# A change to a kernel

A Trainium2 kernel in Tile for eight cores. Each change is traced through the code before it is run; then its result is given, and at the end why.

## The inputs

From the reference program:

~~~python
kernel_name = 'mk_seq_preln_d1_jaxref_r4_1f2186'
~~~

The reference program's inputs, by name, type and shape, before any split over the cores:

~~~text
L0_attn_x: bfloat16 [1, 4096, 512]
L0_attn_A_log: bfloat16 [512, 16]
L0_attn_D: bfloat16 [512]
L0_attn_x_proj_w: bfloat16 [160, 512]
L0_attn_dt_proj_w: bfloat16 [512, 128]
L0_attn_dt_proj_b: bfloat16 [512]
L0_ffn_router_logits: bfloat16 [512, 8]
L0_ffn_gating_einsum: bfloat16 [8, 2, 512, 512]
L0_ffn_linear: bfloat16 [8, 512, 512]
L0_ffn_per_expert_scale: bfloat16 [8]
L0_ffn_router_scale: bfloat16 [512]
~~~

## The kernel

This version passes the check below.

~~~python
import concourse.tile as tile
import concourse.bass as bass
from concourse import mybir
F32 = mybir.dt.float32
BF = mybir.dt.bfloat16
OP = mybir.AluOpType
AF = mybir.ActivationFunctionType
AX = mybir.AxisListType
ET = mybir.EngineType
G = [list(range(8))]
MESH = ("core_a", "core_b", "hbm")
CH = [128, 128, 128, 128]
NC = len(CH)
BASE = [8 * sum(CH[:c]) for c in range(NC)]
def input_shard_spec():
    return {
        "L0_attn_A_log": (MESH, None),
        "L0_ffn_gating_einsum": (MESH, None, None, None),
    }
def kernel(tc, ins, outs):
    nc = tc.nc
    x = ins["L0_attn_x"]
    out = outs[0]
    pid = nc.sync.partition_id()
    dld = [nc.dram_tensor(f"dld{c}", [64, 8, n], F32) for c, n in enumerate(CH)]
    bcd = [nc.dram_tensor(f"bcd{c}", [32, 8, n], F32) for c, n in enumerate(CH)]
    rud = [nc.dram_tensor(f"rud{c}", [128, 8, n], BF) for c, n in enumerate(CH)]
    yrd = [nc.dram_tensor(f"yrd{c}", [n, 8, 64], F32) for c, n in enumerate(CH[:-1])]
    ogd = [nc.dram_tensor(f"ogd{c}", [n, 8, 512], BF) for c, n in enumerate(CH)]
    with tc.sbuf_pool(name="w", bufs=1) as W, tc.sbuf_pool(name="sc", bufs=2) as A:
        early_cm = tc.sbuf_pool(name="early", bufs=1)
        E = early_cm.__enter__()
        xb = W.tile([128, NC, 512], BF, name="xb")
        wx = E.tile([128, 512], BF, name="wx")
        wbc = E.tile([32, 512], BF, name="wbc")
        wdt = E.tile([128, 4, 128], BF, name="wdt")
        bt = W.tile([8, 2, 64], BF, name="bt")
        gl = E.tile([128, 8, 512], BF, name="gl")
        dbc = W.tile([128, 512], BF, name="dbc")
        alog = E.tile([8, 128], BF, name="alog")
        rw = E.tile([128, 4, 8], BF, name="rw")
        rs = E.tile([4, 128], BF, name="rs")
        pes = W.tile([128, 8], BF, name="pes")
        def ldx(c):
            n = CH[c]
            nc.sync.dma_start(out=xb[0:n, c, :], in_=x[0, bass.ds(pid * n + BASE[c], n), :])
        nc.scalar.dma_start(out=wx[:], in_=ins["L0_attn_x_proj_w"][0:128, :])
        nc.scalar.dma_start(out=wdt[:], in_=ins["L0_attn_dt_proj_w"].rearrange("(a p) r -> p a r", p=128))
        ldx(0)
        nc.sync.dma_start(out=wbc[:], in_=ins["L0_attn_x_proj_w"][128:160, :])
        for k in range(2):
            nc.sync.dma_start(out=bt[:, k, :], in_=ins["L0_attn_dt_proj_b"].rearrange("(s d) -> s d", s=8))
        nc.sync.dma_start(out=gl[:], in_=ins["L0_ffn_gating_einsum"][0].rearrange("g (a p) f -> p (g a) f", p=128))
        nc.sync.dma_start(out=alog[:], in_=ins["L0_attn_A_log"].rearrange("(j d) n -> j (d n)", j=8))
        nc.sync.dma_start(out=dbc[:], in_=ins["L0_attn_D"][:].partition_broadcast(128))
        for c in range(1, NC):
            ldx(c)
        nc.sync.dma_start(out=rw[:], in_=ins["L0_ffn_router_logits"].rearrange("(a p) e -> p a e", p=128))
        nc.sync.dma_start(out=rs[:], in_=ins["L0_ffn_router_scale"].rearrange("(a p) -> a p", p=128))
        nc.sync.dma_start(out=pes[:], in_=ins["L0_ffn_per_expert_scale"][:].partition_broadcast(128))
        nhalf = W.tile([128, 1], F32, name="nhalf")
        idb = W.tile([128, 128], BF, name="idb")
        idf = W.tile([128, 128], F32, name="idf")
        seld = W.tile([128, 8, 128], BF, name="seld")
        idd = W.tile([128, 2, 128], BF, name="idd")
        sel32 = W.tile([128, 4, 32], F32, name="sel32")
        nc.vector.memset(nhalf[:], -0.5)
        kw = dict(allow_small_or_imprecise_dtypes=True)
        it = E.tile([128, 128], F32, name="it")
        nc.gpsimd.iota(it[:], pattern=[[-1, 128]], base=0, channel_multiplier=1, **kw)
        nc.vector.tensor_scalar(idf[:], it[:], 0.0, None, OP.is_equal)
        nc.vector.tensor_copy(idb[:], idf[:])
        it2 = E.tile([128, 2, 2, 64], F32, name="it2")
        nc.gpsimd.iota(it2[:], pattern=[[-64, 2], [0, 2], [-1, 64]], base=0, channel_multiplier=1, **kw)
        nc.vector.tensor_scalar(idd[:], it2[:].rearrange("p a b c -> p a (b c)"), 0.0, None, OP.is_equal)
        def consts():
            t1 = E.tile([128, 1024], BF, name="t1")
            it3 = E.tile([128, 8, 8, 16], BF, name="it3")
            nc.gpsimd.iota(it3[:], pattern=[[-8, 8], [-1, 8], [0, 16]], base=0, channel_multiplier=1, **kw)
            i3 = it3[:].rearrange("p a b c -> p (a b c)")
            nc.vector.tensor_scalar(t1[:], i3, 0.0, None, OP.is_equal)
            nc.vector.scalar_tensor_tensor(seld[:].rearrange("p a b -> p (a b)"), i3, 64.0, t1[:], OP.is_equal, OP.add)
            it5 = E.tile([128, 4, 32], F32, name="it5")
            t2 = E.tile([128, 128], F32, name="t2")
            nc.gpsimd.iota(it5[:], pattern=[[128, 4], [-16, 32]], base=0, channel_multiplier=1, **kw)
            i5 = it5[:].rearrange("p a b -> p (a b)")
            nc.vector.tensor_scalar(t2[:], i5, 0.0, None, OP.is_ge)
            nc.vector.scalar_tensor_tensor(sel32[:].rearrange("p a b -> p (a b)"), i5, 15.0, t2[:], OP.is_le, OP.mult)
        wxT = W.tile([128, 4, 128], BF, name="wxT")
        wbcT = W.tile([128, 4, 32], BF, name="wbcT")
        wdtT = W.tile([128, 8, 2, 64], BF, name="wdtT")
        asc = W.tile([128, 8], F32, name="asc")
        rwf = W.tile([128, 4, 8], F32, name="rwf")
        wg = W.tile([128, 8, 4, 1024], BF, name="wg")
        hlast = W.tile([128, 8], F32, name="hlast")
        recu0 = A.tile([128, 8, CH[0]], BF, name="recu")
        yrl = W.tile([128, 8, 64], F32, name="yrl")
        shared = [d[:] for d in dld + bcd + rud + yrd + ogd] + [wg[:].rearrange("p r a h -> p (r a h)"), recu0[:].rearrange("p a b -> p (a b)"), yrl[:].rearrange("p a b -> p (a b)")]
        cc_cm = tc.collective(replica_groups=G, shared_outs=shared, sems=5 * NC + 4)
        cc = cc_cm.__enter__()
        sems = list(cc.sems)
        def exchange(dst, src, **kw):
            sem = sems.pop()
            inc = cc.remote_dma_broadcast_einops(dst, src, remote_sem=sem, **kw)
            cc.wait_inc(sem, inc, acquire=[dst])
        A2A = dict(rearrange="R P S F -> S P R F")
        AG = dict(repeat="R p f -> S p R f")
        with tc.psum_pool(name="qps", bufs=1) as Q:
            def bank(tag, shape, dt=F32):
                return Q.tile(shape, dt, name=tag, bufs=2 if tag == "gp" else 1)
            xds, recus, BCs = {}, {}, {}
            def prologue(c):
                n = CH[c]
                st = A.tile([128, 6], F32, name="st")
                mv = A.tile([128, 2], F32, name="mv")
                rstd = A.tile([128, 1], F32, name="rstd")
                xc = xb[0:n, c, :]
                nc.vector.bn_stats(st[0:n], xc)
                nc.vector.bn_aggr(mv[0:n], st[0:n])
                nc.vector.tensor_scalar(rstd[0:n], mv[0:n, 1:2], 1e-5, None, OP.add)
                nc.gpsimd.tensor_tensor(rstd[0:n], rstd[0:n], nhalf[0:n], OP.pow)
                yield 1
                u = A.tile([128, 512], F32, name="u", bufs=1)
                uh = A.tile([128, 512], BF, name="uh", bufs=1)
                ul = A.tile([128, 512], BF, name="ul", bufs=1)
                nc.vector.tensor_scalar(u[0:n], xc, mv[0:n, 0:1], rstd[0:n], OP.subtract, OP.mult)
                nc.scalar.copy(uh[0:n], u[0:n])
                yield 1
                nc.vector.tensor_sub(ul[0:n], u[0:n], uh[0:n])
                uT = A.tile([128, 4, 2, n], BF, name="uT", bufs=1)
                for k, src in enumerate((uh, ul)):
                    tp = bank(("tk", "gp")[c == 0], [128, 4, n], BF)
                    for a in range(4):
                        nc.tensor.transpose(tp[:, a, :], src[0:n, a * 128:(a + 1) * 128], idb[0:n, 0:n])
                    nc.scalar.copy(uT[:, :, k, :], tp[:])
                    if k == 0:
                        yield 1
                xd = A.tile([128, 512], F32, name="xd")
                nc.gpsimd.tensor_mul(xd[0:n], u[0:n], dbc[0:n])
                nc.gpsimd.tensor_add(xd[0:n], xd[0:n], xc)
                xds[c] = xd
                yield 1
                def proj(dst, w):
                    for k in range(2):
                        for a in range(4):
                            nc.tensor.matmul(dst[:], w[:, a, :], uT[:, a, k, :], start=(a + k == 0), stop=(a + k == 4))
                ps_r = bank(("tk", "gp")[c == 0], [128, n])
                proj(ps_r, wxT)
                drh = A.tile([128, n], BF, name="drh", bufs=1)
                drl = A.tile([128, n], BF, name="drl", bufs=1)
                nc.scalar.copy(drh[:], ps_r[:])
                nc.vector.tensor_sub(drl[:], ps_r[:], drh[:])
                ps_b = bank(("tk", "gp")[c == 0], [32, n])
                proj(ps_b, wbcT)
                paybc = A.tile([32, n], F32, name="paybc", bufs=1)
                nc.scalar.copy(paybc[:], ps_b[:])
                exchange(bcd[c][:], paybc[:], **AG)
                yield "exp"
                sp = A.tile([128, 8, n], F32, name="sp", bufs=1)
                payu = A.tile([128, 8, n], BF, name="payu", bufs=1)
                for hf in range(2):
                    ps = bank(("tk", "gp")[c == 0], [128, 4, n])
                    for i in range(4):
                        s = 4 * hf + i
                        nc.tensor.matmul(ps[:, i, :], bt[:].rearrange("p a b -> p (a b)"), idb[0:8, s:s + 1].broadcast_to([8, n]), start=True, stop=False)
                        lw = wdtT[:, s].rearrange("p a b -> p (a b)")
                        nc.tensor.matmul(ps[:, i, :], lw, drh[:], start=False, stop=False)
                        nc.tensor.matmul(ps[:, i, :], lw, drl[:], start=False, stop=True)
                    nc.scalar.activation(sp[:, 4 * hf:4 * hf + 4, :], ps[:], AF.Softplus)
                yield 1
                for hf in range(2):
                    pu = bank(("tk", "gp")[c == 0], [128, 4, n])
                    for i in range(4):
                        s = 4 * hf + i
                        for k in range(2):
                            nc.tensor.matmul(pu[:, i, :], idd[:, s % 2, :], uT[:, s // 2, k, :], start=(k == 0), stop=(k == 1))
                    sl = slice(4 * hf, 4 * hf + 4)
                    nc.vector.tensor_mul(payu[0:64, sl, :], sp[0:64, sl, :], pu[0:64])
                    nc.vector.tensor_mul(sp[64:128, sl, :], sp[64:128, sl, :], pu[64:128])
                    nc.scalar.copy(payu[64:128, sl, :], sp[64:128, sl, :])
                    if hf == 0:
                        exchange(dld[c][:], sp[0:64], **A2A)
                yield 1
                for hf in range(2):
                    sl = slice(4 * hf, 4 * hf + 4)
                    nc.vector.tensor_sub(payu[64:128, sl, :], sp[64:128, sl, :], payu[64:128, sl, :])
                if c == 0:
                    exchange(recu0[:], payu[:], **A2A)
                else:
                    exchange(rud[c][:], payu[:], **A2A)
                yield 4
                ldbc(c)
            def ldbc(c):
                T = 8 * CH[c]
                r = []
                if c == 0:
                    recus[c] = recu0
                else:
                    recus[c] = A.tile([128, 8, CH[c]], BF, name="recu")
                    nc.sync.dma_start(out=recus[c][:], in_=rud[c][:])
                for k in range(2):
                    t = A.tile([128, T], F32, name="Bq" if k == 0 else "Cq")
                    nc.sync.dma_start(out=t[:], in_=bcd[c][16 * k:16 * k + 16].rearrange("p r t -> p (r t)").unsqueeze(0).broadcast_to([8, 16, T]))
                    r.append(t)
                BCs[c] = r
            def wprep():
                tp = bank("gp", [128, 4, 128], BF)
                for a in range(4):
                    nc.tensor.transpose(tp[:, a, :], wx[:, a * 128:(a + 1) * 128], idb[:])
                nc.scalar.copy(wxT[:], tp[:])
                tp = bank("gp", [128, 4, 128], BF)
                for a in range(4):
                    nc.tensor.transpose(tp[:, a, :], wdt[:, a, :], idb[:])
                for k in range(2):
                    nc.vector.tensor_copy(wdtT[:, :, k, :], tp[:].rearrange("p a (s d) -> p (a s) d", s=2))
                tp = bank("up", [128, 4, 32], BF)
                for a in range(4):
                    nc.tensor.transpose(tp[:, a, :], wbc[:, a * 128:(a + 1) * 128], idb[0:32, 0:32])
                nc.scalar.copy(wbcT[:], tp[:])
            def wprep2():
                sm = bank("up", [128, 64], BF)
                nc.tensor.transpose(sm[:, 0:8], alog[:], idb[0:8, 0:8])
                nc.tensor.transpose(sm[:, 32:36], rs[:], idb[0:4, 0:4])
                nc.scalar.activation(asc[:], sm[:, 0:8], AF.Exp)
                nc.vector.tensor_scalar(asc[:], asc[:], -1.0, None, OP.mult)
                rsT = E.tile([128, 4], F32, name="rsT")
                nc.vector.tensor_scalar(rsT[:], sm[:, 32:36], float(512.0 ** -0.5), None, OP.mult)
                for a in range(4):
                    nc.vector.tensor_scalar(rwf[:, a, :], rw[:, a, :], rsT[:, a:a + 1], None, OP.mult)
            wgT = E.tile([128, 4, 1024], BF, name="wgT")
            def wgate(a):
                tpu = Q.tile([128, 2, 512], BF, name="du")
                for m in range(8):
                    nc.tensor.transpose(tpu[:, m // 4, (m % 4) * 128:(m % 4 + 1) * 128], gl[:, m, a * 128:(a + 1) * 128], idb[:])
                nc.vector.tensor_copy(wgT[:, a, :], tpu[:].rearrange("p a b -> p (a b)"))
            def wsend(a):
                exchange(wg[:, :, a, :], wgT[:, a, :], **AG)
            steps = [(c, j) for c in range(NC) for j in range(8)]
            X, Y, DU, yps, yrs = {}, {}, {}, {}, {}
            def ld(s):
                if s >= len(steps):
                    return
                c, j = steps[s]
                T = 8 * CH[c]
                X[s] = A.tile([128, T], F32, name="X", bufs=5)
                nc.sync.dma_start(out=X[s][:], in_=dld[c][8 * j:8 * j + 8].rearrange("p r t -> p (r t)").unsqueeze(1).broadcast_to([8, 16, T]))
            def duB(s):
                if s >= len(steps):
                    return
                c, j = steps[s]
                n = CH[c]
                DU[s] = Q.tile([128, 8 * n], F32, name="du")
                for g in range(2):
                    nc.tensor.matmul(DU[s][:, g * 4 * n:(g + 1) * 4 * n], seld[:, j, :], recus[c][:, 4 * g:4 * g + 4, :], start=True, stop=True)
            def ex(s):
                if s >= len(steps):
                    return
                c, j = steps[s]
                nc.scalar.activation(X[s][:], X[s][:], AF.Exp, scale=asc[:, j:j + 1])
            def db(s):
                if s >= len(steps):
                    return
                c, j = steps[s]
                Y[s] = A.tile([128, 8 * CH[c]], F32, name="Y", bufs=3)
                nc.vector.tensor_mul(Y[s][:], DU[s][:], BCs[c][0][:])
            def sc(s):
                c, j = steps[s]
                T = 8 * CH[c]
                nc.vector.tensor_tensor_scan(Y[s][:], X[s][:], Y[s][:], 0.0 if c == 0 else hlast[:, j:j + 1], OP.mult, OP.add)
            def hl(s):
                if s < 0:
                    return
                c, j = steps[s]
                T = 8 * CH[c]
                if c < NC - 1:
                    nc.scalar.copy(hlast[:, j:j + 1], Y[s][:, T - 1:T])
            def pm(s):
                c, j = steps[s]
                nc.gpsimd.tensor_mul(X[s][:], Y[s][:], BCs[c][1][:])
            def ns(s):
                if s < 0:
                    return
                c, j = steps[s]
                n = CH[c]
                if j == 0:
                    yps[c] = Q.tile([128, 2, 2 * n], F32, name="y")
                for g in range(4):
                    nc.tensor.matmul(yps[c][32 * g:32 * g + 32, j // 4, :], sel32[:, j % 4, :], X[s][:, g * 2 * n:(g + 1) * 2 * n],
                                     start=(j % 4 == 0), stop=(j % 4 == 3), tile_position=(0, 32 * g), skip_group_check=True)
            M = {}
            def post(c):
                n = CH[c]
                ysb = A.tile([128, 2, 2 * n], F32, name="u2T", bufs=1)
                nc.scalar.copy(ysb[:], yps[c][:])
                yield 1
                yT = bank("tk", [128, 2, 2, 128])
                for jh in range(2):
                    for tb in range(2):
                        nc.tensor.transpose(yT[0:n, jh, tb, :], ysb[:, jh, tb * n:(tb + 1) * n], idf[:])
                yt = A.tile([128, 8, 64], F32, name="yt", bufs=1)
                for jh in range(2):
                    nc.scalar.copy(yt[0:n, :, jh * 32:(jh + 1) * 32].rearrange("p (g t) c -> p t g c", t=2),
                                   yT[0:n, jh].rearrange("p t (g c) -> p t g c", g=4))
                if c < NC - 1:
                    yr = A.tile([128, 8, 64], F32, name="yr", bufs=1)
                    exchange(yrd[c][:], yt[0:n], **A2A)
                    yield 3
                    nc.sync.dma_start(out=yr[0:n], in_=yrd[c][:])
                else:
                    yr = yrl
                    exchange(yr[0:n], yt[0:n], **A2A)
                yield 2
                x1 = A.tile([128, 512], F32, name="x1")
                st = A.tile([128, 6], F32, name="st")
                mv = A.tile([128, 2], F32, name="mv")
                rstd = A.tile([128, 1], F32, name="rstd")
                r2 = A.tile([128, 1], F32, name="r2")
                nc.vector.tensor_add(x1[0:n], yr[0:n].rearrange("p a b -> p (a b)"), xds[c][0:n])
                nc.vector.bn_stats(st[0:n], x1[0:n])
                nc.vector.bn_aggr(mv[0:n], st[0:n])
                nc.vector.tensor_scalar(rstd[0:n], mv[0:n, 1:2], 1e-5, None, OP.add)
                nc.gpsimd.tensor_tensor(rstd[0:n], rstd[0:n], nhalf[0:n], OP.pow)
                yield 1
                u2 = A.tile([128, 512], F32, name="u2", bufs=1)
                nc.vector.tensor_scalar(u2[0:n], x1[0:n], mv[0:n, 0:1], rstd[0:n], OP.subtract, OP.mult)
                nc.vector.tensor_mul(r2[0:n], mv[0:n, 1:2], rstd[0:n])
                nc.vector.tensor_mul(r2[0:n], r2[0:n], rstd[0:n])
                nc.vector.tensor_scalar(r2[0:n], r2[0:n], 1e-6, None, OP.add)
                nc.gpsimd.tensor_tensor(r2[0:n], r2[0:n], nhalf[0:n], OP.pow)
                tps = bank("tk", [128, 4, n])
                for a in range(4):
                    nc.tensor.transpose(tps[:, a, :], u2[0:n, a * 128:(a + 1) * 128], idf[0:n, 0:n])
                u2T = A.tile([128, 4, n], F32, name="u2T", bufs=1)
                u2b = A.tile([128, 4, n], BF, name="u2b")
                nc.scalar.copy(u2T[:], tps[:])
                nc.scalar.copy(u2b[:], tps[:])
                yield "exp"
                lps = bank("tk", [128, 8])
                for a in range(4):
                    nc.tensor.matmul(lps[0:n], u2T[:, a, :], rwf[:, a, :], start=(a == 0), stop=(a == 3))
                lg = A.tile([128, 16], F32, name="lg")
                mx = A.tile([128, 8], F32, name="mx")
                nm = A.tile([128, 1], F32, name="nm")
                rep = A.tile([128, 16], F32, name="rep")
                exx = A.tile([128, 8], F32, name="exx")
                wt = A.tile([128, 8], F32, name="wt")
                sm = A.tile([128, 1], F32, name="sm")
                nc.vector.memset(lg[0:n, 8:16], -3e38)
                nc.vector.tensor_scalar(lg[0:n, 0:8], lps[0:n], r2[0:n], None, OP.mult)
                nc.vector.max(mx[0:n], lg[0:n, 0:8])
                nc.vector.tensor_scalar(nm[0:n], mx[0:n, 0:1], -1.0, None, OP.mult)
                nc.vector.memset(mx[0:n, 2:8], -3e38)
                nc.vector.match_replace(rep[0:n], mx[0:n], lg[0:n], 3e38)
                nc.scalar.activation(exx[0:n], lg[0:n, 0:8], AF.Exp, bias=nm[0:n])
                yield 1
                nc.vector.tensor_tensor(wt[0:n], rep[0:n, 0:8], lg[0:n, 0:8], OP.not_equal)
                nc.vector.tensor_mul(wt[0:n], wt[0:n], exx[0:n])
                nc.vector.reduce_sum(sm[0:n], wt[0:n], axis=AX.X)
                nc.vector.reciprocal(sm[0:n], sm[0:n])
                nc.vector.scalar_tensor_tensor(wt[0:n], wt[0:n], sm[0:n], pes[0:n], OP.mult, OP.mult)
                wtp = bank("tk", [8, n])
                nc.tensor.transpose(wtp[:], wt[0:n], idf[0:n, 0:n])
                wT = A.tile([8, n], BF, name="wT", bufs=1)
                nc.vector.tensor_copy(wT[:], wtp[:])
                yield 1
                wb = A.tile([128, 8, n], BF, name="wb")
                for hf in range(2):
                    wbp = bank("tk", [128, 4, n])
                    for i in range(4):
                        e = 4 * hf + i
                        nc.tensor.matmul(wbp[:, i, :], idb[0:8, e:e + 1].broadcast_to([8, 128]), wT[:], start=True, stop=True)
                    nc.scalar.copy(wb[:, 4 * hf:4 * hf + 4, :], wbp[:])
                M[c] = dict(x1=x1, u2b=u2b, wb=wb)
                experts.extend((c, e) for e in range(8))
            experts, GU, ACT_ = [], {}, {}
            def uw(k):
                c, e = k
                m = M[c]
                n = CH[c]
                t = A.tile([128, 4, n], BF, name="u2w", bufs=2)
                nc.gpsimd.tensor_mul(t[:], m["u2b"][:], m["wb"][:, e:e + 1, :].broadcast_to([128, 4, n]))
                m[e] = t
            def gu(k):
                c, e = k
                m = M[c]
                n = CH[c]
                gp = bank("gp", [128, 4, n])
                up = bank("up", [128, 4, n])
                for kk, (dst, src) in enumerate(((gp, m["u2b"]), (up, m[e]))):
                    for h in range(4):
                        for a in range(4):
                            o = kk * 512 + h * 128
                            nc.tensor.matmul(dst[:, h, :], wg[:, e, a, o:o + 128], src[:, a, :], start=(a == 0), stop=(a == 3))
                ub = A.tile([128, 4, n], BF, name="ub")
                nc.scalar.copy(ub[:], up[:])
                GU[k] = (gp, ub)
            def act(k):
                c, e = k
                n = CH[c]
                gp, ub = GU.pop(k)
                ge = A.tile([128, 4, n], BF, name="ge")
                nc.scalar.activation(ge[:], gp[:], AF.Gelu_apprx_tanh)
                ACT_[k] = (ge, ub)
            def mul(k):
                c, e = k
                n = CH[c]
                ge, ub = ACT_.pop(k)
                ac = A.tile([128, 4, n], BF, name="ac")
                nc.vector.tensor_mul(ac[:], ub[:], ge[:])
                ACT_[k] = ac
            def dn(k):
                c, e = k
                n = CH[c]
                ac = ACT_.pop(k)
                if e == 0:
                    M[c]["acc"] = Q.tile([128, 512], F32, name="acc")
                acc = M[c]["acc"]
                for h in range(4):
                    nc.tensor.matmul(acc[0:n], ac[:, h, :], lin[:, e, h, :], start=(e == 0 and h == 0), stop=(e == 7 and h == 3), skip_group_check=True)
                if e == 7:
                    tasks.append(fin(c))
            def fin(c):
                    n = CH[c]
                    acc = M[c]["acc"]
                    ob = A.tile([128, 512], BF, name="ob", bufs=1)
                    nc.vector.tensor_add(ob[0:n], acc[0:n], M[c]["x1"][0:n])
                    exchange(ogd[c][:], ob[0:n], **AG)
                    yield 4
                    nc.sync.dma_start(out=out[0, BASE[c]:BASE[c] + 8 * n, :].rearrange("(r p) f -> p r f", p=n), in_=ogd[c][:])
            p0 = prologue(0)
            next(p0)
            next(p0)
            wprep()
            for _ in p0:
                pass
            consts()
            wprep2()
            for a in range(4):
                wgate(a)
            for s in range(3):
                ld(s)
            man = tc.manual_schedule(engines={ET.PE, ET.Activation, ET.DVE, ET.Pool, ET.SP})
            man.__enter__()
            tasks, idle, done = [], {}, []
            def point(exp=False):
                for t in list(tasks):
                    w = idle.get(id(t), 0)
                    if w == "exp":
                        if not exp:
                            continue
                    elif w > 1:
                        idle[id(t)] = w - 1
                        continue
                    w = next(t, "end")
                    if w == "end":
                        tasks.remove(t)
                        idle.pop(id(t), None)
                        done.append(t)
                    else:
                        idle[id(t)] = w
            ex(0)
            duB(0)
            db(0)
            NS = len(steps)
            pend, cur = [], []
            for s in range(NS):
                even = s % 2 == 0
                if s % 8 == (1 if s >= 8 else 0) and s // 8 + 1 < NC:
                    tasks.append(prologue(s // 8 + 1))
                if even:
                    pend, cur = cur, experts[:2]
                    del experts[:2]
                    for k in cur:
                        if k[1] not in M[k[0]]:
                            uw(k)
                    ex(s + 1)
                    if pend:
                        dn(pend[0])
                elif len(cur) > 1:
                    gu(cur[1])
                point()
                if not even and cur:
                    act(cur[0])
                duB(s + 1)
                ns(s - 1)
                if s % 8 == 0 and s >= 8:
                    tasks.append(post(s // 8 - 1))
                sc(s)
                if even and len(pend) > 1:
                    mul(pend[1])
                hl(s - 1)
                pm(s)
                if even:
                    ex(s + 2)
                point(even)
                db(s + 1)
                if even:
                    if cur:
                        gu(cur[0])
                else:
                    if len(pend) > 1:
                        dn(pend[1])
                    if len(cur) > 1:
                        act(cur[1])
                    if cur:
                        mul(cur[0])
                point()
                if 1 <= s <= 4:
                    wsend(s - 1)
                if s == 5:
                    early_cm.__exit__(None, None, None)
                    lin_cm = tc.sbuf_pool(name="lin", bufs=1, reuse_waits="tile")
                    L = lin_cm.__enter__()
                    lin = L.tile([128, 8, 4, 512], BF, name="lin")
                if 5 <= s <= 12:
                    e = s - 5
                    nc.sync.dma_start(out=lin[:, e], in_=ins["L0_ffn_linear"][e].rearrange("(a p) f -> p a f", p=128))
                ld(s + 3)
            hl(NS - 1)
            ns(NS - 1)
            tasks.append(post(NC - 1))
            if len(pend) > 1 and NS % 2:
                dn(pend[1])
            if len(cur) > 1:
                mul(cur[1])
            prev = cur
            while experts or prev or tasks:
                if experts:
                    k = experts.pop(0)
                    if k[1] not in M[k[0]]:
                        uw(k)
                    gu(k)
                    if experts:
                        uw(experts[0])
                    act(k)
                    mul(k)
                    prev.append(k)
                    if len(prev) > 1:
                        dn(prev.pop(0))
                elif prev:
                    dn(prev.pop(0))
                point(True)
            man.__exit__(None, None, None)
            cc_cm.__exit__(None, None, None)
            lin_cm.__exit__(None, None, None)
~~~

## The check

Each version is built for the chip and then run in the instruction-level simulator with its race detector on. The run must end, and the outputs must be finite and agree with the reference within bounds. A version can fail by a data race, a semaphore race, a deadlock, NaN or inf, wrong values, a read of memory that it has not written, or a refusal by the build. The simulator fills memory that was never written with NaN and refuses most reads of bytes that still belong to an earlier tile. Tile gives a tile its slot at its first write; tiles of one tag take their slots in the order in which the code first writes them, while other ready work may be reordered; a deadlock over slots is found when the kernel is built.

## Change 1, to the kernel above

~~~diff
--- before.py
+++ after.py
@@ -30,7 +30,7 @@
     with tc.sbuf_pool(name="w", bufs=1) as W, tc.sbuf_pool(name="sc", bufs=2) as A:
         early_cm = tc.sbuf_pool(name="early", bufs=1)
         E = early_cm.__enter__()
-        xb = W.tile([128, NC, 512], BF, name="xb")
+        xbs = {}
         wx = E.tile([128, 512], BF, name="wx")
         wbc = E.tile([32, 512], BF, name="wbc")
         wdt = E.tile([128, 4, 128], BF, name="wdt")
@@ -43,18 +43,18 @@
         pes = W.tile([128, 8], BF, name="pes")
         def ldx(c):
             n = CH[c]
-            nc.sync.dma_start(out=xb[0:n, c, :], in_=x[0, bass.ds(pid * n + BASE[c], n), :])
+            xbs[c] = A.tile([128, 512], BF, name="xb")
+            nc.sync.dma_start(out=xbs[c][0:n], in_=x[0, bass.ds(pid * n + BASE[c], n), :])
         nc.scalar.dma_start(out=wx[:], in_=ins["L0_attn_x_proj_w"][0:128, :])
+        nc.scalar.dma_start(out=alog[:], in_=ins["L0_attn_A_log"].rearrange("(j d) n -> j (d n)", j=8))
         nc.scalar.dma_start(out=wdt[:], in_=ins["L0_attn_dt_proj_w"].rearrange("(a p) r -> p a r", p=128))
         ldx(0)
         nc.sync.dma_start(out=wbc[:], in_=ins["L0_attn_x_proj_w"][128:160, :])
         for k in range(2):
             nc.sync.dma_start(out=bt[:, k, :], in_=ins["L0_attn_dt_proj_b"].rearrange("(s d) -> s d", s=8))
         nc.sync.dma_start(out=gl[:], in_=ins["L0_ffn_gating_einsum"][0].rearrange("g (a p) f -> p (g a) f", p=128))
-        nc.sync.dma_start(out=alog[:], in_=ins["L0_attn_A_log"].rearrange("(j d) n -> j (d n)", j=8))
         nc.sync.dma_start(out=dbc[:], in_=ins["L0_attn_D"][:].partition_broadcast(128))
-        for c in range(1, NC):
-            ldx(c)
+        ldx(1)
         nc.sync.dma_start(out=rw[:], in_=ins["L0_ffn_router_logits"].rearrange("(a p) e -> p a e", p=128))
         nc.sync.dma_start(out=rs[:], in_=ins["L0_ffn_router_scale"].rearrange("(a p) -> a p", p=128))
         nc.sync.dma_start(out=pes[:], in_=ins["L0_ffn_per_expert_scale"][:].partition_broadcast(128))
@@ -109,87 +109,114 @@
             def bank(tag, shape, dt=F32):
                 return Q.tile(shape, dt, name=tag, bufs=2 if tag == "gp" else 1)
             xds, recus, BCs = {}, {}, {}
+            sent = set()
             def prologue(c):
                 n = CH[c]
+                early = c < 2
+                def ps(shape, dt=F32):
+                    return bank("gp" if early else "tk", shape, dt)
                 st = A.tile([128, 6], F32, name="st")
                 mv = A.tile([128, 2], F32, name="mv")
                 rstd = A.tile([128, 1], F32, name="rstd")
-                xc = xb[0:n, c, :]
+                xc = xbs[c][0:n]
                 nc.vector.bn_stats(st[0:n], xc)
                 nc.vector.bn_aggr(mv[0:n], st[0:n])
                 nc.vector.tensor_scalar(rstd[0:n], mv[0:n, 1:2], 1e-5, None, OP.add)
+                yield
                 nc.gpsimd.tensor_tensor(rstd[0:n], rstd[0:n], nhalf[0:n], OP.pow)
-                yield 1
+                yield
+                yield "dve"
                 u = A.tile([128, 512], F32, name="u", bufs=1)
                 uh = A.tile([128, 512], BF, name="uh", bufs=1)
                 ul = A.tile([128, 512], BF, name="ul", bufs=1)
                 nc.vector.tensor_scalar(u[0:n], xc, mv[0:n, 0:1], rstd[0:n], OP.subtract, OP.mult)
+                yield
                 nc.scalar.copy(uh[0:n], u[0:n])
-                yield 1
-                nc.vector.tensor_sub(ul[0:n], u[0:n], uh[0:n])
+                yield
                 uT = A.tile([128, 4, 2, n], BF, name="uT", bufs=1)
-                for k, src in enumerate((uh, ul)):
-                    tp = bank(("tk", "gp")[c == 0], [128, 4, n], BF)
+                def tr(k, src):
+                    tp = ps([128, 4, n], BF)
                     for a in range(4):
                         nc.tensor.transpose(tp[:, a, :], src[0:n, a * 128:(a + 1) * 128], idb[0:n, 0:n])
-                    nc.scalar.copy(uT[:, :, k, :], tp[:])
-                    if k == 0:
-                        yield 1
-                xd = A.tile([128, 512], F32, name="xd")
+                    return tp
+                yield "tk"
+                tp = tr(0, uh)
+                yield
+                nc.scalar.copy(uT[:, :, 0, :], tp[:])
+                rel()
+                yield "dve"
+                nc.vector.tensor_sub(ul[0:n], u[0:n], uh[0:n])
+                yield "tk"
+                tp = tr(1, ul)
+                yield
+                nc.scalar.copy(uT[:, :, 1, :], tp[:])
+                rel()
+                xd = A.tile([128, 512], F32, name="xd", bufs=3)
                 nc.gpsimd.tensor_mul(xd[0:n], u[0:n], dbc[0:n])
+                yield
                 nc.gpsimd.tensor_add(xd[0:n], xd[0:n], xc)
                 xds[c] = xd
-                yield 1
                 def proj(dst, w):
                     for k in range(2):
                         for a in range(4):
                             nc.tensor.matmul(dst[:], w[:, a, :], uT[:, a, k, :], start=(a + k == 0), stop=(a + k == 4))
-                ps_r = bank(("tk", "gp")[c == 0], [128, n])
+                yield "tk"
+                ps_r = ps([128, n])
                 proj(ps_r, wxT)
+                yield
                 drh = A.tile([128, n], BF, name="drh", bufs=1)
                 drl = A.tile([128, n], BF, name="drl", bufs=1)
                 nc.scalar.copy(drh[:], ps_r[:])
+                yield "dve"
                 nc.vector.tensor_sub(drl[:], ps_r[:], drh[:])
-                ps_b = bank(("tk", "gp")[c == 0], [32, n])
+                rel()
+                yield "tk"
+                ps_b = ps([32, n])
                 proj(ps_b, wbcT)
+                yield
                 paybc = A.tile([32, n], F32, name="paybc", bufs=1)
                 nc.scalar.copy(paybc[:], ps_b[:])
+                rel()
+                yield
                 exchange(bcd[c][:], paybc[:], **AG)
-                yield "exp"
                 sp = A.tile([128, 8, n], F32, name="sp", bufs=1)
                 payu = A.tile([128, 8, n], BF, name="payu", bufs=1)
                 for hf in range(2):
-                    ps = bank(("tk", "gp")[c == 0], [128, 4, n])
+                    yield "tk"
+                    yield "pre"
+                    p = ps([128, 4, n])
                     for i in range(4):
                         s = 4 * hf + i
-                        nc.tensor.matmul(ps[:, i, :], bt[:].rearrange("p a b -> p (a b)"), idb[0:8, s:s + 1].broadcast_to([8, n]), start=True, stop=False)
+                        nc.tensor.matmul(p[:, i, :], bt[:].rearrange("p a b -> p (a b)"), idb[0:8, s:s + 1].broadcast_to([8, n]), start=True, stop=False)
                         lw = wdtT[:, s].rearrange("p a b -> p (a b)")
-                        nc.tensor.matmul(ps[:, i, :], lw, drh[:], start=False, stop=False)
-                        nc.tensor.matmul(ps[:, i, :], lw, drl[:], start=False, stop=True)
-                    nc.scalar.activation(sp[:, 4 * hf:4 * hf + 4, :], ps[:], AF.Softplus)
-                yield 1
+                        nc.tensor.matmul(p[:, i, :], lw, drh[:], start=False, stop=False)
+                        nc.tensor.matmul(p[:, i, :], lw, drl[:], start=False, stop=True)
+                    yield "exp"
+                    nc.scalar.activation(sp[:, 4 * hf:4 * hf + 4, :], p[:], AF.Softplus)
+                    rel()
                 for hf in range(2):
-                    pu = bank(("tk", "gp")[c == 0], [128, 4, n])
+                    yield "tk"
+                    pu = ps([128, 4, n])
                     for i in range(4):
                         s = 4 * hf + i
                         for k in range(2):
                             nc.tensor.matmul(pu[:, i, :], idd[:, s % 2, :], uT[:, s // 2, k, :], start=(k == 0), stop=(k == 1))
                     sl = slice(4 * hf, 4 * hf + 4)
+                    yield "dve"
                     nc.vector.tensor_mul(payu[0:64, sl, :], sp[0:64, sl, :], pu[0:64])
                     nc.vector.tensor_mul(sp[64:128, sl, :], sp[64:128, sl, :], pu[64:128])
+                    rel()
+                    yield
                     nc.scalar.copy(payu[64:128, sl, :], sp[64:128, sl, :])
                     if hf == 0:
                         exchange(dld[c][:], sp[0:64], **A2A)
-                yield 1
                 for hf in range(2):
                     sl = slice(4 * hf, 4 * hf + 4)
+                    yield "dve"
                     nc.vector.tensor_sub(payu[64:128, sl, :], sp[64:128, sl, :], payu[64:128, sl, :])
-                if c == 0:
-                    exchange(recu0[:], payu[:], **A2A)
-                else:
-                    exchange(rud[c][:], payu[:], **A2A)
-                yield 4
-                ldbc(c)
+                yield
+                exchange(recu0[:] if c == 0 else rud[c][:], payu[:], **A2A)
+                sent.add(c)
             def ldbc(c):
                 T = 8 * CH[c]
                 r = []
@@ -292,52 +319,66 @@
                 n = CH[c]
                 ysb = A.tile([128, 2, 2 * n], F32, name="u2T", bufs=1)
                 nc.scalar.copy(ysb[:], yps[c][:])
-                yield 1
+                yield "tk"
                 yT = bank("tk", [128, 2, 2, 128])
                 for jh in range(2):
                     for tb in range(2):
                         nc.tensor.transpose(yT[0:n, jh, tb, :], ysb[:, jh, tb * n:(tb + 1) * n], idf[:])
+                yield
                 yt = A.tile([128, 8, 64], F32, name="yt", bufs=1)
                 for jh in range(2):
                     nc.scalar.copy(yt[0:n, :, jh * 32:(jh + 1) * 32].rearrange("p (g t) c -> p t g c", t=2),
                                    yT[0:n, jh].rearrange("p t (g c) -> p t g c", g=4))
+                rel()
+                yield
                 if c < NC - 1:
                     yr = A.tile([128, 8, 64], F32, name="yr", bufs=1)
                     exchange(yrd[c][:], yt[0:n], **A2A)
-                    yield 3
+                    for _ in range(5):
+                        yield
                     nc.sync.dma_start(out=yr[0:n], in_=yrd[c][:])
+                    for _ in range(3):
+                        yield
                 else:
                     yr = yrl
                     exchange(yr[0:n], yt[0:n], **A2A)
-                yield 2
+                    for _ in range(4):
+                        yield
                 x1 = A.tile([128, 512], F32, name="x1")
                 st = A.tile([128, 6], F32, name="st")
                 mv = A.tile([128, 2], F32, name="mv")
                 rstd = A.tile([128, 1], F32, name="rstd")
                 r2 = A.tile([128, 1], F32, name="r2")
+                yield "dve"
                 nc.vector.tensor_add(x1[0:n], yr[0:n].rearrange("p a b -> p (a b)"), xds[c][0:n])
                 nc.vector.bn_stats(st[0:n], x1[0:n])
                 nc.vector.bn_aggr(mv[0:n], st[0:n])
                 nc.vector.tensor_scalar(rstd[0:n], mv[0:n, 1:2], 1e-5, None, OP.add)
+                yield
                 nc.gpsimd.tensor_tensor(rstd[0:n], rstd[0:n], nhalf[0:n], OP.pow)
-                yield 1
+                yield
+                yield "dve"
                 u2 = A.tile([128, 512], F32, name="u2", bufs=1)
                 nc.vector.tensor_scalar(u2[0:n], x1[0:n], mv[0:n, 0:1], rstd[0:n], OP.subtract, OP.mult)
                 nc.vector.tensor_mul(r2[0:n], mv[0:n, 1:2], rstd[0:n])
                 nc.vector.tensor_mul(r2[0:n], r2[0:n], rstd[0:n])
                 nc.vector.tensor_scalar(r2[0:n], r2[0:n], 1e-6, None, OP.add)
+                yield "tk"
                 nc.gpsimd.tensor_tensor(r2[0:n], r2[0:n], nhalf[0:n], OP.pow)
                 tps = bank("tk", [128, 4, n])
                 for a in range(4):
                     nc.tensor.transpose(tps[:, a, :], u2[0:n, a * 128:(a + 1) * 128], idf[0:n, 0:n])
+                yield
                 u2T = A.tile([128, 4, n], F32, name="u2T", bufs=1)
                 u2b = A.tile([128, 4, n], BF, name="u2b")
                 nc.scalar.copy(u2T[:], tps[:])
                 nc.scalar.copy(u2b[:], tps[:])
-                yield "exp"
+                rel()
+                yield "tk"
                 lps = bank("tk", [128, 8])
                 for a in range(4):
                     nc.tensor.matmul(lps[0:n], u2T[:, a, :], rwf[:, a, :], start=(a == 0), stop=(a == 3))
+                yield "dve"
                 lg = A.tile([128, 16], F32, name="lg")
                 mx = A.tile([128, 8], F32, name="mx")
                 nm = A.tile([128, 1], F32, name="nm")
@@ -347,31 +388,40 @@
                 sm = A.tile([128, 1], F32, name="sm")
                 nc.vector.memset(lg[0:n, 8:16], -3e38)
                 nc.vector.tensor_scalar(lg[0:n, 0:8], lps[0:n], r2[0:n], None, OP.mult)
+                rel()
                 nc.vector.max(mx[0:n], lg[0:n, 0:8])
                 nc.vector.tensor_scalar(nm[0:n], mx[0:n, 0:1], -1.0, None, OP.mult)
                 nc.vector.memset(mx[0:n, 2:8], -3e38)
                 nc.vector.match_replace(rep[0:n], mx[0:n], lg[0:n], 3e38)
+                nc.vector.tensor_tensor(wt[0:n], rep[0:n, 0:8], lg[0:n, 0:8], OP.not_equal)
+                yield "exp"
                 nc.scalar.activation(exx[0:n], lg[0:n, 0:8], AF.Exp, bias=nm[0:n])
-                yield 1
-                nc.vector.tensor_tensor(wt[0:n], rep[0:n, 0:8], lg[0:n, 0:8], OP.not_equal)
+                yield
+                yield "dve"
                 nc.vector.tensor_mul(wt[0:n], wt[0:n], exx[0:n])
                 nc.vector.reduce_sum(sm[0:n], wt[0:n], axis=AX.X)
                 nc.vector.reciprocal(sm[0:n], sm[0:n])
                 nc.vector.scalar_tensor_tensor(wt[0:n], wt[0:n], sm[0:n], pes[0:n], OP.mult, OP.mult)
+                yield "tk"
                 wtp = bank("tk", [8, n])
                 nc.tensor.transpose(wtp[:], wt[0:n], idf[0:n, 0:n])
+                yield
                 wT = A.tile([8, n], BF, name="wT", bufs=1)
-                nc.vector.tensor_copy(wT[:], wtp[:])
-                yield 1
+                nc.scalar.copy(wT[:], wtp[:])
+                rel()
                 wb = A.tile([128, 8, n], BF, name="wb")
                 for hf in range(2):
+                    yield "tk"
                     wbp = bank("tk", [128, 4, n])
                     for i in range(4):
                         e = 4 * hf + i
                         nc.tensor.matmul(wbp[:, i, :], idb[0:8, e:e + 1].broadcast_to([8, 128]), wT[:], start=True, stop=True)
+                    yield
                     nc.scalar.copy(wb[:, 4 * hf:4 * hf + 4, :], wbp[:])
-                M[c] = dict(x1=x1, u2b=u2b, wb=wb)
-                experts.extend((c, e) for e in range(8))
+                    rel()
+                    if hf == 0:
+                        M[c] = dict(x1=x1, u2b=u2b, wb=wb)
+                    experts.extend((c, e) for e in range(4 * hf, 4 * hf + 4))
             experts, GU, ACT_ = [], {}, {}
             def uw(k):
                 c, e = k
@@ -387,6 +437,8 @@
                 gp = bank("gp", [128, 4, n])
                 up = bank("up", [128, 4, n])
                 for kk, (dst, src) in enumerate(((gp, m["u2b"]), (up, m[e]))):
+                    if kk:
+                        point()
                     for h in range(4):
                         for a in range(4):
                             o = kk * 512 + h * 128
@@ -424,40 +476,50 @@
                     acc = M[c]["acc"]
                     ob = A.tile([128, 512], BF, name="ob", bufs=1)
                     nc.vector.tensor_add(ob[0:n], acc[0:n], M[c]["x1"][0:n])
+                    yield
                     exchange(ogd[c][:], ob[0:n], **AG)
-                    yield 4
+                    for _ in range(6):
+                        yield
                     nc.sync.dma_start(out=out[0, BASE[c]:BASE[c] + 8 * n, :].rearrange("(r p) f -> p r f", p=n), in_=ogd[c][:])
+            lock, tasks, want, man_on = [None], [], {}, [False]
+            def rel():
+                lock[0] = None
+            def point(*kinds):
+                for t in list(tasks):
+                    w = want.get(t)
+                    if w == "tk":
+                        if lock[0] is not None:
+                            continue
+                        lock[0] = t
+                    elif w is not None and w not in kinds and scanning[0]:
+                        continue
+                    w = next(t, "end")
+                    if w == "end":
+                        tasks.remove(t)
+                        want.pop(t, None)
+                    else:
+                        want[t] = w
             p0 = prologue(0)
-            next(p0)
-            next(p0)
+            for _ in range(4):
+                next(p0)
             wprep()
             for _ in p0:
                 pass
             consts()
             wprep2()
+            ld(0)
+            ldbc(0)
+            ld(1)
+            ld(2)
+            for _ in prologue(1):
+                pass
             for a in range(4):
                 wgate(a)
-            for s in range(3):
-                ld(s)
+            for c in range(2, NC):
+                ldx(c)
             man = tc.manual_schedule(engines={ET.PE, ET.Activation, ET.DVE, ET.Pool, ET.SP})
             man.__enter__()
-            tasks, idle, done = [], {}, []
-            def point(exp=False):
-                for t in list(tasks):
-                    w = idle.get(id(t), 0)
-                    if w == "exp":
-                        if not exp:
-                            continue
-                    elif w > 1:
-                        idle[id(t)] = w - 1
-                        continue
-                    w = next(t, "end")
-                    if w == "end":
-                        tasks.remove(t)
-                        idle.pop(id(t), None)
-                        done.append(t)
-                    else:
-                        idle[id(t)] = w
+            scanning = [True]
             ex(0)
             duB(0)
             db(0)
@@ -465,26 +527,29 @@
             pend, cur = [], []
             for s in range(NS):
                 even = s % 2 == 0
-                if s % 8 == (1 if s >= 8 else 0) and s // 8 + 1 < NC:
-                    tasks.append(prologue(s // 8 + 1))
+                c, j = steps[s]
+                if j == 0 and c + 2 < NC:
+                    tasks.append(prologue(c + 2))
                 if even:
                     pend, cur = cur, experts[:2]
                     del experts[:2]
                     for k in cur:
-                        if k[1] not in M[k[0]]:
-                            uw(k)
+                        uw(k)
                     ex(s + 1)
                     if pend:
                         dn(pend[0])
-                elif len(cur) > 1:
-                    gu(cur[1])
-                point()
-                if not even and cur:
-                    act(cur[0])
+                    point("pre")
+                else:
+                    if len(cur) > 1:
+                        gu(cur[1])
+                    point()
+                    if cur:
+                        act(cur[0])
                 duB(s + 1)
                 ns(s - 1)
-                if s % 8 == 0 and s >= 8:
-                    tasks.append(post(s // 8 - 1))
+                if j == 0 and c > 0:
+                    tasks.append(post(c - 1))
+                point()
                 sc(s)
                 if even and len(pend) > 1:
                     mul(pend[1])
@@ -492,19 +557,23 @@
                 pm(s)
                 if even:
                     ex(s + 2)
-                point(even)
+                    point("dve", "exp")
+                else:
+                    point("dve")
                 db(s + 1)
                 if even:
                     if cur:
                         gu(cur[0])
+                    point()
                 else:
                     if len(pend) > 1:
                         dn(pend[1])
+                    point()
                     if len(cur) > 1:
                         act(cur[1])
                     if cur:
                         mul(cur[0])
-                point()
+                point("dve")
                 if 1 <= s <= 4:
                     wsend(s - 1)
                 if s == 5:
@@ -515,12 +584,14 @@
                 if 5 <= s <= 12:
                     e = s - 5
                     nc.sync.dma_start(out=lin[:, e], in_=ins["L0_ffn_linear"][e].rearrange("(a p) f -> p a f", p=128))
+                if j == 4 and c + 1 < NC:
+                    assert c + 1 in sent, c
+                    ldbc(c + 1)
                 ld(s + 3)
+            scanning[0] = False
             hl(NS - 1)
             ns(NS - 1)
             tasks.append(post(NC - 1))
-            if len(pend) > 1 and NS % 2:
-                dn(pend[1])
             if len(cur) > 1:
                 mul(cur[1])
             prev = cur
@@ -532,6 +603,7 @@
                     gu(k)
                     if experts:
                         uw(experts[0])
+                    point()
                     act(k)
                     mul(k)
                     prev.append(k)
@@ -539,7 +611,7 @@
                         dn(prev.pop(0))
                 elif prev:
                     dn(prev.pop(0))
-                point(True)
+                point()
             man.__exit__(None, None, None)
             cc_cm.__exit__(None, None, None)
             lin_cm.__exit__(None, None, None)
~~~

### Trace

**Step 1, the diff in order.**
- `xb` leaves pool W (4 × 1024 bytes) and becomes tag "xb" in A, two slots of 1024 bytes. `ldx(1)` is early; `ldx(2)` and `ldx(3)` come before the manual schedule.
- The `alog` load moves to the scalar queue.
- `prologue` takes "gp" banks for c < 2, otherwise "tk" (`bufs=1`). It gains many yields with the kinds "tk", "dve", "pre" and "exp"; `xd` goes to `bufs=3`; `ldbc` moves out; `sent` is recorded.
- `post` and `fin` get the same yields. `wT` is copied by ScalarE, the `not_equal` moves earlier, and experts are queued per half.
- `gu` calls `point()` between its halves.
- `rel` and `lock` are new, and `point` is rewritten. Prologue 1 runs before the manual schedule; `prologue(c + 2)` is appended at j = 0.
- `ldbc(c + 1)` runs at j = 4 behind an assert.

**Step 2, space.** W loses 4096 bytes; A gains 2 × 1024 for "xb" and 2048 for the third `xd`. The net change is zero. PSUM tags keep their counts: gp 2, up 1, tk 1, du 2, y 1, acc 1, which is 8 banks.

**Step 3, names.** `point` reads `scanning`, which is set before the first call of `point` in the loop. `rel` and `lock` are defined before `prologue(0)` runs. `want` is keyed by the generator and popped at its end. Nothing is unbound.

**Step 4, `xb` slots.** `ldx(2)` takes the slot of chunk 0, whose last reader is `nc.gpsimd.tensor_add(xd[0:n], xd[0:n], xc)` of prologue 0. `ldx(3)` takes that of chunk 1. Both prologues are fully emitted before those loads, so both slots come free.

**Step 5, points per step.** Name the five scheduling points of a step A to E. Even: A `point("pre")`, B `point()`, C `point("dve", "exp")`, D `point()`, E `point("dve")`. Odd: A, B and D are plain, C and E are "dve". Before M[0] exists there are no experts, so `gu` adds no point.

Prologue 2 is appended at s = 0:
- 0A statistics, 0B pow, 0C yields "dve", 0E `u`, 1A `uh`, 1B asks for tk.
- 1C `tr(0)`, 1D copy into `uT`, 1E `ul`, 2A `tr(1)`, 2B copy and `xd` mul, 2C `xd` add.
- 2D `ps_r`, 2E `drh`, 3C `drl`, 3D `ps_b`, 3E `paybc`, 4A exchange.
- 4B takes the lock and yields "pre"; 6A matmuls of half 0; 6C Softplus and `rel()`; 6D takes the lock, wants "pre".
- 8A matmuls of half 1; 8C Softplus, `rel()`, asks for tk for `pu` of half 0.

So prologue 2 is still running when `prologue(3)` is appended at s = 8.

**Step 6, the overlap at s = 8 and 9.** The task order is prologue 2, prologue 3, post 0.
- 8A: prologue 3 statistics. 8B: pow; post 0 copies `ysb` and asks for tk.
- 8C: prologue 2 releases; prologue 3 yields "dve"; post 0 takes the lock and writes `yT`.
- 8D: prologue 2 is refused; post 0 copies `yt` and releases.
- 8E: prologue 2 takes the lock and writes `pu` of half 0; prologue 3 writes `u`; post 0 exchanges.
- 9A: prologue 3 copies `uh`. 9B: it asks for tk.
- 9C: prologue 2 multiplies and calls `rel()`; in the same scan prologue 3 takes the lock and emits `tp = tr(0, uh)`.
- 9D: prologue 2 copies `payu`, exchanges, and asks for tk for half 1; prologue 3 emits `nc.scalar.copy(uT[:, :, 0, :], tp[:])` and calls `rel()`.
- 9E: prologue 2 takes the lock and emits `pu` of half 1.

**Step 7, does the early `uT` write of chunk 3 find a slot?** `uT = A.tile([128, 4, 2, n], BF, name="uT", bufs=1)` has one slot, and n is 128 in both chunks. Chunk 2's tile is still read by `nc.tensor.matmul(pu[:, i, :], idd[:, s % 2, :], uT[:, s // 2, k, :], ...)` for half 1, emitted at 9E. Chunk 3's first write is the ScalarE copy of 9D. That copy must therefore wait for the TensorE matmuls of 9E. By itself this would only be a wait across engines, since the two sit on different queues.

**Step 8, can those matmuls run first?** They write `pu = ps([128, 4, n])`, which for c = 2 is `bank("tk", ...)` with one slot. The tk tiles are first written in code order: `pu` half 0 (8E), `tr(0)` of prologue 3 (9C), `pu` half 1 (9E). `pu` half 1 can take the slot only when the `tr(0)` tile is released, and that tile's only reader is the ScalarE copy of 9D. So:
- the copy (9D) waits for the `uT` slot, held until `pu` half 1 (9E) has read chunk 2's `uT`;
- `pu` half 1 waits for the tk slot, held until the copy (9D) has read `tp`.

That is a closed cycle. The `lock` does not prevent it: it orders the emission of tk users, while the copy that frees the bank itself needs another single-slot tag. No reordering escapes it, since `tr(0)` is written before `pu` half 1 in the code, and PE and Activation are under `manual_schedule`. Every core has the same program.

**Step 9, `xd` with three slots.** Its fourth tile (prologue 3) waits for the add into `x1` of post 0. By the emission schedule the Pool mul falls at 10D and the `x1` add at 10E. Between them no DVE instruction needs later Pool work, so this is a wait without a cycle.

**Step 10, the asserts.** At s = 4, `sent` holds {0, 1}. By emission prologue 2 adds itself at 11D (10C multiplies, 10D copy, 10E and 11C subtractions, 11D exchange), before s = 12. The Python emission therefore passes this assert, and the fault surfaces only when slots are assigned. Prologue 3 has until s = 20; its remaining "pre" waits alternate with post 0's users of the lock, and that count is not carried further.

**Step 11, remaining edits.** `wT` by `nc.scalar.copy` reads PSUM and writes SBUF, legal for ScalarE. M[c] is set at the first half, and `wb[:, e]` for e < 4 is written before those experts are queued. `alog` is loaded before `wprep2` reads it.

**Step 12, weighing.** The cycle of steps 7 and 8 is certain and is met when slots are given out during the build, before any simulation could show values or races. Nothing earlier was found that would refuse the kernel. The forecast is a deadlock over the "uT" and "tk" slots at s = 9.

Verdict before the run: it deadlocks (chance of passing: 4 in 100).

### Result

The version deadlocked.

~~~text
concourse.bass_interp.DeadlockException: Deadlock detected!
Tile tk_791 (needed by I-792, InstMatmult from kernel.py::203) is waiting for a slot of tag 'tk' (without tag= or offset=, a tile's tag is its name) of pool 'qps' (bufs=1); all of that tag's slots are held by tk_780.
Tile uT_774 (needed by I-790, InstTensorCopy from kernel.py::145) is waiting for a slot of tag 'uT' (without tag= or offset=, a tile's tag is its name) of pool 'sc' (bufs=1); all of that tag's slots are held by uT_523.
Tile X_896 (needed by I-897, InstDMACopy from kernel.py::273) is waiting for a slot of tag 'X' (without tag= or offset=, a tile's tag is its name) of pool 'sc' (bufs=5); all of that tag's slots are held by X_684, X_699, X_763, X_803, X_842.
Tile xd_833 (needed by I-834, InstTensorTensor from kernel.py::155) is waiting for a slot of tag 'xd' (without tag= or offset=, a tile's tag is its name) of pool 'sc' (bufs=3); all of that tag's slots are held by xd_205, xd_351, xd_554.
If the tiles on a line above must be live at the same time, raise bufs= for their tag or give some of them another tag.
Core 0, ins I-793, InstMatmult from kernel.py::203 deadlocked waiting for instruction I-792, InstMatmult from kernel.py::203 to start in instruction I-793
Core 0, ins I-794, InstMatmult from kernel.py::203 deadlocked waiting for instruction I-793, InstMatmult from kernel.py::203 to start in instruction I-794
Core 0, ins I-798, InstMatmult from kernel.py::203 deadlocked waiting for instruction I-793, InstMatmult from kernels/tile_own_0
~~~

## Trying a fix

Steps 7 and 8 found it: uT_774 (I-790, the copy) waits for uT_523, and tk_791 (I-792, half 1 of `pu`) waits for tk_780. X_896 and xd_833 are queued behind. The missing order is chunk 3's `tr(0, uh)` after chunk 2's last `uT` read; a gate adds it without space.

~~~diff
--- before.py
+++ after.py
@@ -110,5 +110,5 @@
                 return Q.tile(shape, dt, name=tag, bufs=2 if tag == "gp" else 1)
             xds, recus, BCs = {}, {}, {}
-            sent = set()
+            sent, freed = set(), set()
             def prologue(c):
                 n = CH[c]
@@ -140,4 +140,6 @@
                         nc.tensor.transpose(tp[:, a, :], src[0:n, a * 128:(a + 1) * 128], idb[0:n, 0:n])
                     return tp
+                while c > 0 and ("uT", c - 1) not in freed:
+                    yield
                 yield "tk"
                 tp = tr(0, uh)
@@ -202,4 +204,6 @@
                         for k in range(2):
                             nc.tensor.matmul(pu[:, i, :], idd[:, s % 2, :], uT[:, s // 2, k, :], start=(k == 0), stop=(k == 1))
+                    if hf == 1:
+                        freed.add(("uT", c))
                     sl = slice(4 * hf, 4 * hf + 4)
                     yield "dve"
@@ -345,4 +349,6 @@
                     for _ in range(4):
                         yield
+                while c > 1 and ("x1", c - 2) not in freed:
+                    yield
                 x1 = A.tile([128, 512], F32, name="x1")
                 st = A.tile([128, 6], F32, name="st")
@@ -477,4 +483,5 @@
                     ob = A.tile([128, 512], BF, name="ob", bufs=1)
                     nc.vector.tensor_add(ob[0:n], acc[0:n], M[c]["x1"][0:n])
+                    freed.add(("x1", c))
                     yield
                     exchange(ogd[c][:], ob[0:n], **AG)
~~~

Chunk 3 asks for tk at 9E and copies into `uT` at 10D, after the matmuls of 9E. Its `sent` then falls at 19D, before the assert of s = 20. A second fault was hidden: `x1` has two slots, and chunk 2 would write it at 26C before `fin(0)` reads chunk 0's at 27D, both on VectorE. The second gate moves that write to 28C. Space is unchanged; an uncounted slot or a race remains the risk. Chance of passing: 80 in 100.

The patched version passed the check.

The run confirms that the patched version as a whole passes; it was not run on a chip. The patch cures the fault: the `uT` gate follows the slot's last reader. It moves chunk 3's first transpose from 9C to 10C, behind chunk 2's last `pu` matmuls; chunk 2 still ends later, at 11D, so most of the overlap stays. The `x1` gate was not tested alone, so its need rests on the count. `sp` and `payu`, also single-slot, stay apart across chunks by the count of points alone and could take the same gate.

## Why change 1 failed

The rule comes from the code and the stated slot order: tiles of one tag are first written in code order, and a slot frees only after its last reader. An instruction that frees one single-slot tag must not wait for another whose last reader comes behind the first tag's next tile. The lock covers only emission on the bank, not `uT`. Before the change the `prologue` calls were appended one chunk apart with few yields, so one ended before the next began.

On a chip. The build stops while the instructions are being ordered, so no program exists and nothing reaches a chip.

The trace in hindsight. Steps 7 and 8 decided it and hold, as does the schedule of steps 5 and 6 under them. Step 1 is loose in saying that `post` and `fin` get the same yields, since `fin` gains only plain ones and `post` has no "pre". The message also lists the wait of step 9 on `xd`, but does not show it closing a cycle of its own. Step 10's doubt about prologue 3 reaching s = 20 is settled for the failing version: carried further, the count of step 6 has prologue 3 add itself to `sent` at 19D, and the run ended in a deadlock, not in that assert. The patched version gets past the assert too. The trace did not carry the count to `x1`, whose two slots the forecast of the try examined; no run showed a fault there.

To carry over. When a generator is split into finer yields and a second instance may start before the first ends, list every tag both use and the number of its slots, those with `bufs=1` first. A lock on one tag does not help if the instruction that frees its slot must first write another tag whose slots are all held, and the reader that would free one of them comes behind the next tile of the locked tag.
